# A change to a kernel

A Trainium2 kernel in raw Bass. Each change is traced through the code before it is run; then its result is given, and at the end why.

## The inputs

From the reference program:

~~~python
kernel_name = 'mk_cond_resid_d2_seqx_r2_b13ec0'
~~~

The reference program's inputs, by name, type and shape:

~~~text
x: float32 [8, 1024, 512]
cond_512: float32 [8, 256]
L0_cond_weight: float32 [512, 512]
L0_cond_bias: float32 [512]
L0_cond_affine_w: float32 [512, 256]
L0_cond_affine_b: float32 [512]
L1_cond_k_aff_w: float32 [512, 256]
L1_cond_k_aff_b: float32 [512]
L1_cond_k_w: float32 [512, 512]
L1_cond_k_b: float32 [512]
L1_cond_o_aff_w: float32 [512, 256]
L1_cond_o_aff_b: float32 [512]
L1_cond_o_w: float32 [512, 512]
L1_cond_o_b: float32 [512]
~~~

## The kernel

This version passes the check below. Parts that the changes do not touch are left out, as marked.

~~~python
from contextlib import ExitStack
import concourse.bass as bass
from concourse import mybir
F32 = mybir.dt.float32
F32R = mybir.dt.float32r
ALU = mybir.AluOpType
ACT = mybir.ActivationFunctionType
AX_X = mybir.AxisListType.X
P = 128
HEADS = 16
EPS = 1e-8
CLAMP = 256.0
DMA = 16
def build(nc, xT, condT, wT, affT, aff_b, lin_b, block_ones, token_mask, head_diag, dim_eye, outT):
    F, NT = xT.shape
    SD, B = condT.shape
    HD = F // HEADS
    KB = F // P
    SB = SD // P
    HR = P // HD
    T = 256
    N = NT // T
    PER_BATCH = NT // B // T
    R = P // HD
    TB = T // R
    TG = P // HEADS
    NG = T // TG
    QS = 8
    CT = 4
    PB = 512 // P
    NPB = QS // PB
    DEPTH = 4
    NX1 = DEPTH + 2
    FIRST_LOOP = DEPTH + 2
# ... lines 35 to 41 stand in the diff
    xT_v = xT.rearrange("(k p) t -> p k t", p=P)
    outT_v = outT.rearrange("(k p) t -> p k t", p=P)
    with ExitStack() as ctx:
        def sb(name, shape, dt=F32):
            return ctx.enter_context(nc.sbuf_tensor(name, [P] + shape, dt))
        def ps(name, shape):
            return ctx.enter_context(nc.psum_tensor(name, [P] + shape, F32))
        def sem(name):
            return ctx.enter_context(nc.semaphore(name))
        w_hi = [sb(f"w_hi{l}", [KB, F], F32R) for l in range(3)]
        w_lo = [sb(f"w_lo{l}", [KB, F], F32R) for l in range(3)]
        style = [sb(f"style{l}", [KB, B]) for l in range(3)]
        style_sq = [sb(f"style_sq{l}", [KB, HD]) for l in range(3)]
        style_t = sb("style_t", [KB, HD])
        demod = [sb(f"demod{l}", [KB, B]) for l in range(3)]
        norm = [sb(f"norm{l}", [KB, HD]) for l in range(3)]
        norm_t = sb("norm_t", [KB, HD])
        affb_sb = [sb(f"affb{l}", [KB]) for l in range(3)]
        bias_sb = [sb(f"bias{l}", [KB]) for l in range(3)]
        cond_sb = sb("cond", [SB, HD])
# ... lines 62 to 64 left out
        x_sb = sb("x", [2, KB, T])
        x1_sb = sb("x1", [NX1, KB, T])
        x_hi, x_lo = sb("x_hi", [2, KB, T], F32R), sb("x_lo", [2, KB, T], F32R)
# ... lines 68 to 82 left out
        y_hi, y_lo = sb("y_hi", [2, KB, T], F32R), sb("y_lo", [2, KB, T], F32R)
        o_sb = sb("o", [2, KB, T])
# ... lines 85 to 91 left out
        def sums_of(c):
            return x_sb[:, c % 2] if c in (N - 4, N - 3) else o_sb[:, c % 2]
        k_dram = nc.dram_tensor("k_turned", (2, F, T), F32).ap()
        v_dram = nc.dram_tensor("v_turned", (2, P, TB * HEADS), F32).ap()
        y_dram = nc.dram_tensor("y_turned", (2, F, T), F32).ap()
# ... lines 97 to 99 left out
            return [flat[:, h * a * b:(h + 1) * a * b].rearrange("p (a b) -> p a b", a=a) for h in range(n)]
        aff_v = [halves(t, SB, F, 1)[0] for t in (o_sb[:, 0], y_sb[:, :, :, :], yr_sb[:, :, :])]
        w_raw = halves(p_bd[:, :, :, :], KB, F) + halves(v_sb[:, :, :, :], KB, F, 1)
        w_sq = [halves(t, KB, F, 1)[0] for t in (x1_sb[:, 1:3], kx_sb[:, :], o_sb[:, :])]
        parts = (KB, 2, 2)
        lin_ps = ps("lin_ps", [NLB, 512])
        s_ps = ps("s_ps", [2, 512])
        y_ps = ps("y_ps", [NPB, 512])
# ... lines 108 to 113 stand in the diff
        k_out_landed, k_in_landed = sem("k_out_landed"), sem("k_in_landed")
        y_out_landed, y_in_landed = sem("y_out_landed"), sem("y_in_landed")
        y_last_landed = [sem(f"y_last_landed{h}") for h in range(2)]
        st_o = [sem(f"st_o{i}") for i in range(2)]
        st_x = [sem(f"st_x{i}") for i in range(2)]
        g_eps, g_pad, g_warm, g_zero = sem("g_eps"), sem("g_pad"), sem("g_warm"), sem("g_zero")
        g_kbd, a_kbd, v_kbd = sem("g_kbd"), sem("a_kbd"), sem("v_kbd")
        v_odd = sem("v_odd")
        pe_style, v_stt, v_style = sem("pe_style"), sem("v_stt"), sem("v_style")
        v_ssq, a_wsq = sem("v_ssq"), sem("a_wsq")
        pe_norm, a_norm, v_nt, v_demod = sem("pe_norm"), sem("a_norm"), sem("v_nt"), sem("v_demod")
        a_whi, v_wlo = sem("a_whi"), sem("v_wlo")
        pe_lin, a_lin = sem("pe_lin"), sem("a_lin")
        a_xhi, v_xlo = sem("a_xhi"), sem("v_xlo")
        v_clip, v_x1 = sem("v_clip"), sem("v_x1")
        a_x1hi, v_x1lo = sem("a_x1hi"), sem("v_x1lo")
        v_krhs, v_v = sem("v_krhs"), sem("v_v")
        pe_s, a_even, v_sc = sem("pe_s"), sem("a_even"), sem("v_sc")
        v_max, v_sub, a_exp = sem("v_max"), sem("v_sub"), sem("a_exp")
        v_sum, v_rcp, v_prob, v_pt = sem("v_sum"), sem("v_rcp"), sem("v_prob"), sem("v_pt")
        v_pbd, a_pbd = sem("v_pbd"), sem("a_pbd")
        pe_pv, a_y = sem("pe_pv"), sem("a_y")
        a_yhi, v_ylo = sem("a_yhi"), sem("v_ylo")
        v_out = sem("v_out")
        def blocks(l, c, ms=range(KB)):
            return [("lin", l, c, m) for m in ms]
        def one(step, c):
            return [(step, c)]
        def split_done(l, h):
            return sum(parts[:l]) + h + 1
        last = N - 1
# ... lines 145 to 153 stand in the diff
            + blocks(K, 3) + blocks(L0, 5) + one("scores", 2) + one("pv", 1)
            + blocks(K, 4) + blocks(O, 0) + one("scores", 3) + one("pv", 2)
            + blocks(K, 5) + blocks(O, 1) + one("scores", 4) + one("pv", 3))
        pe_program += [step for i in range(FIRST_LOOP, last - 1) for step in pe_steps(i)]
        pe_program += (
            blocks(L0, last - 1) + blocks(L0, last) + blocks(K, last - 1) + one("pv", last - 3) + one("scores", last - 2)
            + blocks(K, last) + blocks(O, last - 5, [0, 1]) + one("scores", last - 1) + blocks(O, last - 5, [2, 3])
            + one("pv", last - 2) + blocks(O, last - 4, [0]) + one("scores", last) + blocks(O, last - 4, [1, 2, 3])
            + one("pv", last - 1) + blocks(O, last - 3) + one("pv", last) + blocks(O, last - 2) + blocks(O, last - 1)
            + blocks(O, last))
        block_no = {}
        for step in pe_program:
            if step[0] == "lin":
# ... lines 167 to 172 left out
        @block.sync
        def _(sp):
            def load_first_x(h):
                ks = slice(h * KB // 2, (h + 1) * KB // 2)
                sp.dma_start(x_sb[:, 0, ks], xT_v[:, ks, 0:T]).then_inc(ld_x0[h], DMA)
            def load_x(c):
                if c >= 2:
                    sp.wait_ge(v_x1, 2 * (c - 1))
# ... lines 181 to 186 stand in the diff
                ks = slice(h * KB // parts[l], (h + 1) * KB // parts[l])
                sp.dma_start(w_raw[l][:, ks], wT[l].rearrange("(k p) f -> p k f", p=P)[:, ks]).then_inc(
                    ld_w[l][h], DMA)
            def k_to_dram(c):
                sp.wait_ge(a_lin, done(K, c, KB - 1))
                if c >= 2:
                    sp.wait_ge(k_in_landed, DMA * HR * (c - 1))
                sp.dma_start(k_dram[c % 2].rearrange("(k p) t -> p k t", p=P), kx_sb[:, c % 2]).then_inc(
                    k_out_landed, DMA)
            def k_blocks_to_dram(c, ms):
                sp.wait_ge(k_in_landed, DMA * HR * (c - 1))
                for m in ms:
                    sp.wait_ge(a_lin, done(K, c, m))
                    sp.dma_start(k_dram[c % 2].rearrange("(k p) t -> p k t", p=P)[:, m], kx_sb[:, c % 2, m]
                                 ).then_inc(k_out_landed, DMA)
            def k_from_dram(c):
                sp.wait_ge(k_out_landed, DMA * k_transfers(c))
                if c:
                    sp.wait_ge(v_krhs, c)
                for r in range(R):
                    t0 = (r % 2 * 2 + r // 2) * TB
                    sp.dma_start(k_st[HD * r:HD * (r + 1)],
                                 k_dram[c % 2].rearrange("(n d) t -> d n t", d=HD)[:, :, t0:t0 + TB]
                                 ).then_inc(k_in_landed, DMA)
            def v_to_dram(c):
                sp.wait_ge(v_krhs, c + 1)
                if c >= 2:
                    sp.wait_ge(v_in_landed, DMA * CT * (c - 1))
                sp.dma_start(v_dram[c % 2], k_rhs[:, :, :].rearrange("p w n -> p (w n)")).then_inc(v_out_landed, DMA)
            def v_from_dram(c):
                sp.wait_ge(v_out_landed, DMA * (c + 1))
                if c:
                    sp.wait_ge(v_v, c)
                src = v_dram[c % 2].rearrange("(r d) (c s) -> d r c s", d=HD, c=CT)
                for ct in range(CT):
                    sp.dma_start(k_v[HD * ct:HD * (ct + 1)].rearrange("p r x n -> p r (x n)"),
                                 src[:, :, ct]).then_inc(v_in_landed, DMA)
            def y_to_dram(c, js=range(HR)):
                sp.wait_ge(a_y, 2 * (c + 1))
                if c >= 2:
                    sp.wait_ge(y_in_landed, DMA * (c - 1))
                for j in js:
                    sp.dma_start(y_dram[c % 2].rearrange("(n d) t -> d n t", d=HD)[:, :, j * TB:(j + 1) * TB],
                                 y_sb[HD * j:HD * (j + 1), :, :, :].rearrange("p n l s -> p n (l s)")
                                 ).then_inc(y_out_landed, DMA)
            def y_from_dram(c):
                sp.wait_ge(y_out_landed, DMA * HR * (c + 1))
                if c:
                    sp.wait_ge(a_yhi, 2 * c)
                    sp.wait_ge(v_ylo, 2 * c)
                sp.dma_start(yr_sb[:], y_dram[c % 2].rearrange("(k p) t -> p k t", p=P)).then_inc(y_in_landed, DMA)
            def last_y_from_dram():
                sp.wait_ge(y_out_landed, DMA * HR * N)
                sp.wait_ge(k_out_landed, DMA * k_transfers(last - 1))
                for h in range(2):
                    ks = slice(h * KB // 2, (h + 1) * KB // 2)
                    sp.dma_start(yr_last[:, ks], y_dram[last % 2].rearrange("(k p) t -> p k t", p=P)[:, ks]).then_inc(
                        y_last_landed[h], DMA)
            def store(c, h, parts):
                ks = slice(h * KB // parts, (h + 1) * KB // parts)
# ... lines 247 to 259 stand in the diff
            sp.dma_start(tok_mask[:], token_mask).then_inc(ld_small, DMA)
            for l in (K, O):
                load_affine(l)
                load_affine_bias(l)
                for h in range(parts[l]):
                    load_weights(l, h)
            load_x(2)
            load_x(3)
# ... lines 268 to 280 left out
            y_to_dram(0)
# ... lines 282 to 297 left out
            for i in range(FIRST_LOOP, last - 1):
# ... lines 299 to 301 left out
                y_to_dram(i - 3)
# ... lines 303 to 309 left out
            y_to_dram(last - 4)
# ... lines 311 to 313 left out
            v_to_dram(last - 2)
            k_blocks_to_dram(last - 1, range(1, KB))
            k_from_dram(last - 1)
            v_from_dram(last - 2)
            k_blocks_to_dram(last, range(KB))
            v_to_dram(last - 1)
            k_from_dram(last)
            y_to_dram(last - 3)
# ... lines 322 to 329 stand in the diff
            y_to_dram(last, range(HR // 2))
            store(last - 5, 0, 1)
            store(last - 4, 0, 1)
            last_y_from_dram()
            store(last - 3, 0, 1)
            store(last - 2, 0, 1)
            store(last - 1, 0, 1)
            for h in range(2):
                store(last, h, 2)
            for b in range(2):
                sp.wait_ge(st_o[b], DMA * (len(range(b, N, 2)) - 1 + (b == last % 2)))
                sp.wait_ge(st_x[b], DMA)
        @block.gpsimd
        def _(pool):
            pool.memset(p_turned[:, 0:TG, :], 0.0).then_inc(g_warm, 1)
            pool.memset(cond_sb[:, :, B:HD], 0.0).then_inc(g_pad, 1)
            for l in range(3):
                pool.memset(style_sq[l][:, :, B:HD], 0.0).then_inc(g_pad, 1)
            pool.memset(eps_sb[:, :], EPS).then_inc(g_eps, 1)
            pool.memset(k_bd[:, :, :, :], 0.0).then_inc(g_zero, 1)
            def spread_k(c):
                pool.wait_ge(v_krhs, c + 1)
                for r in range(POOL_GROUPS if c < last else 1):
                    pool.tensor_copy(k_bd[HD * r:HD * (r + 1), r], k_rhs[HD * r:HD * (r + 1)]).then_inc(g_kbd, 1)
            pool.wait_ge(g_zero, 1)
            for c in range(N):
                spread_k(c)
        @block.tensor
        def _(pe):
            def operands(l, c):
                if l == K:
                    return x1_parts(c)
                return (x_hi[:, c % 2], x_lo[:, c % 2]) if l == L0 else (y_hi[:, c % 2], y_lo[:, c % 2])
# ... lines 363 to 370 stand in the diff
                        h = k // (KB // 2)
                        pe.wait_ge(split[l][0], 2 * c + h + 1)
                        pe.wait_ge(split[l][1], 2 * c + h + 1)
                    if m == 0 and c == 0 and k * parts[l] % KB == 0:
                        pe.wait_ge(a_whi, split_done(l, k * parts[l] // KB))
# ... lines 376 to 381 stand in the diff
                                mm.then_inc(pe_lin, 1)
            def warm(n):
                pe.wait_ge(g_warm, 1)
                idle = p_turned[:, 0:TG, :].rearrange("p g h -> p (g h)")
                for _ in range(n):
# ... lines 387 to 404 stand in the diff
                    for j in range(4):
                        mm = pe.matmul(y_ps[HD * j:HD * (j + 1), 1, l * P:(l + 1) * P], style_sq[l][:, k, :],
                                       columns_turned(w_sq[l], k)[:, j], start=(k == 0), stop=(k == KB - 1))
                mm.then_inc(pe_norm, 1)
            def scores(c):
                if c < last:
                    pe.wait_ge(g_kbd, POOL_GROUPS * (c + 1))
# ... lines 412 to 418 left out
                for x in range(2):
                    for q in range(QS // 2):
                        for ct in range(CT):
                            w = (ct * 2 + x) * QS + 2 * q
                            mm = pe.matmul(s_ps[HD * ct:HD * (ct + 1), x, q * P:(q + 1) * P],
# ... lines 424 to 426 left out
                mm.then_inc(pe_s, 1)
            def pv(c):
# ... lines 429 to 435 left out
                for q in range(QS):
                    for j in range(4):
                        hi, x = j // 2, j % 2
                        grp = ((x * QS // 2 + q // 2) * 2 + hi) * 2 + q % 2
                        mm = pe.matmul(y_ps[HD * j:HD * (j + 1), q // PB, (q % PB) * P:(q % PB + 1) * P],
                                       v_sb[:, c % 2, j * QS + q],
                                       p_bd[:, grp].rearrange("p t h -> p (t h)"), start=True, stop=True)
                mm.then_inc(pe_pv, 1)
            stages = {"warm": warm, "lin": linear, "styles": styles, "norms": norms, "scores": scores, "pv": pv}
# ... lines 445 to 447 left out
        def _(act):
            evacuated = []
            def evacuate(l, c, m, out):
# ... lines 451 to 454 left out
                if c == 0 and m == 0:
                    act.wait_ge(v_demod, l + 1)
                src = lin_ps[:, block_no[(l, c, m)] % NLB, 0:T]
                if l == O:
                    src = src.rearrange("p (j l s) -> p j l s", j=4, l=2)
                act.activation(out, src, ACT.Identity, bias=bias_sb[l][:, m:m + 1],
                               scale=demod[l][:, m, b:b + 1]).then_inc(a_lin, 1)
# ... lines 462 to 468 stand in the diff
            def x_hi_of(c, h):
                if c == 0:
                    act.wait_ge(ld_x0[h], DMA)
                else:
                    act.wait_ge(ld_x[c % 2], DMA * (c // 2 + c % 2))
                if c >= 2:
                    act.wait_ge(pe_lin, done(L0, c - 2, KB - 1))
                hi_part(L0, c, h, x_hi[:, c % 2], x_sb[:, c % 2], a_xhi)
            def weights_hi(l, h):
                ks = slice(h * KB // parts[l], (h + 1) * KB // parts[l])
                act.wait_ge(ld_w[l][h], DMA)
                act.activation(w_hi[l][:, ks], w_raw[l][:, ks], ACT.Copy).then_inc(a_whi, 1)
            def weights_squared(l):
                act.activation(w_sq[l], w_raw[l], ACT.Square).then_inc(a_wsq, 1)
            def roots(l):
                act.wait_ge(pe_norm, l + 1)
                act.activation(norm[l][:].rearrange("p m b -> p (m b)"), y_ps[:, 1, l * P:(l + 1) * P], ACT.Sqrt,
# ... lines 486 to 497 stand in the diff
            x_hi_of(1, 1)
            act.wait_ge(g_eps, 1)
            roots(L0)
            act.wait_ge(ld_small, DMA * SMALL)
            def x1_hi_of(c, h):
                if c and h == 0:
                    act.wait_ge(pe_lin, done(K, c - 1, KB - 1) if c < last else done(L0, last - 1, KB - 1))
                act.wait_ge(v_x1, 2 * c + h + 1)
                hi_part(K, c, h, x1_parts(c)[0], x1_sb[:, c % NX1], a_x1hi)
            def y_hi_of(c, h):
# ... lines 508 to 511 left out
                if c >= 2:
                    act.wait_ge(pe_lin, done(O, c - 2, KB - 1))
                hi_part(O, c, h, y_hi[:, c % 2], results_of(c), a_yhi)
            def even_scores(c):
                if c == 0:
                    act.wait_ge(v_wlo, split_done(O, 1))
# ... lines 518 to 521 left out
                act.activation(sc[:], s_ps[:, :, :].rearrange("p x (g o n) -> p (x g) o n", o=2, n=HEADS)[:, :, 0],
                               ACT.Copy, scale=odd_mask[:, 0:1]).then_inc(a_even, 1)
            def evacuate_y(c, l):
# ... lines 525 to 537 left out
            def exponentials(c):
                act.wait_ge(v_sub, c + 1)
                act.activation(sc[:], sc[:], ACT.Exp, scale=SCALE).then_inc(a_exp, 1)
            def spread_some(c, t):
# ... lines 542 to 545 left out
            def copy_keys(c):
# ... lines 547 to 549 left out
                for r in range(POOL_GROUPS if c < last else 2, R):
                    act.activation(k_bd[HD * r:HD * (r + 1), r], k_rhs[HD * r:HD * (r + 1)], ACT.Copy).then_inc(a_kbd, 1)
            def l0_out(c, m):
                if m == 0 and c >= NX1:
                    act.wait_ge(v_out, 2 * (c - NX1 + 1))
                evacuate(L0, c, m, x1_sb[:, c % NX1, m])
            def k_out(c, m):
                if m == 0 and c >= 2:
                    act.wait_ge(k_out_landed, DMA * (c - 1))
                evacuate(K, c, m, kx_sb[:, c % 2, m])
            def o_out(c, m):
                if m == 0 and c in (last - 3, last - 2):
                    act.wait_ge(v_x1, 2 * (c + 3))
                elif m == 0 and c >= 2:
                    act.wait_ge(st_o[c % 2], DMA * (c // 2 if c < last - 1 else last // 2 - 1))
                evacuate(O, c, m, sums_of(c)[:, m].rearrange("p (l j s) -> p j l s", l=2, j=4))
            def act_steps(i):
                c0, c1, c2, c3, c4 = range(i, i - 5, -1)
                return [
                    (c2, even_scores), (c0, l0_out, 0), (c2, exponentials), (c0, l0_out, 1), (c0, l0_out, 2),
                    (c0, x1_hi_of, 0), (c0, l0_out, 3), (c4, o_out, 0), (c0, x1_hi_of, 1), (c2, spread_some, 0),
                    (c4, o_out, 1), (c2, spread_some, 1), (i + 1, x_hi_of, 0), (c4, o_out, 2), (c2, spread_some, 2),
                    (i + 1, x_hi_of, 1), (c4, o_out, 3), (c2, spread_some, 3), (c1, copy_keys), (c0, k_out, 0),
                    (c3, y_hi_of, 0), (c0, k_out, 1), (c3, y_hi_of, 1), (c0, k_out, 2), (c0, k_out, 3),
# ... lines 574 to 611 stand in the diff
                (last - 5, o_out, 2), (last - 1, exponentials), (last - 5, o_out, 3), (last, copy_keys),
                (last - 2, evacuate_y, 0), (last - 2, evacuate_y, 1), (last - 1, spread_some, 0), (last, even_scores),
                (last - 1, spread_some, 1), (last - 1, spread_some, 2), (last - 1, spread_some, 3),
                (last - 3, y_hi_of, 0), (last - 3, y_hi_of, 1), (last, exponentials), (last - 4, o_out, 0),
                (last - 4, o_out, 1), (last - 4, o_out, 2), (last - 4, o_out, 3), (last - 1, evacuate_y, 0),
                (last - 1, evacuate_y, 1), (last, spread_some, 0), (last, spread_some, 1), (last, spread_some, 2),
                (last, spread_some, 3), (last - 3, o_out, 0), (last - 3, o_out, 1), (last - 2, y_hi_of, 0),
                (last - 2, y_hi_of, 1), (last - 3, o_out, 2), (last - 3, o_out, 3), (last, evacuate_y, 0),
                (last, evacuate_y, 1), (last, results_to_dram), (last - 2, o_out, 0), (last - 2, o_out, 1),
                (last - 1, y_hi_of, 0), (last - 1, y_hi_of, 1), (last - 2, o_out, 2), (last - 2, o_out, 3),
                (last - 1, o_out, 0), (last - 1, o_out, 1), (last, y_hi_of, 0), (last, y_hi_of, 1),
                (last - 1, o_out, 2), (last - 1, o_out, 3), (last, o_out, 0), (last, o_out, 1), (last, o_out, 2),
                (last, o_out, 3)]
# ... lines 625 to 627 left out
        def _(dve):
            def lo_part(l, c, h, out, src, hi, made, raised):
                b = c // PER_BATCH
                dve.wait_ge(made, 2 * c + h + 1)
                for k in range(h * KB // 2, (h + 1) * KB // 2):
                    v = dve.scalar_tensor_tensor(out=out[:, k], in0=src[:, k], scalar=style[l][:, k, b:b + 1],
                                                 in1=hi[:, k], op0=ALU.mult, op1=ALU.subtract)
                v.then_inc(raised, 1)
            def x_lo_of(c, h):
                lo_part(L0, c, h, x_lo[:, c % 2], x_sb[:, c % 2], x_hi[:, c % 2], a_xhi, v_xlo)
            def x1_lo_of(c, h):
# ... lines 639 to 654 stand in the diff
                dve.tensor_tensor(w_lo[l][:, ks], w_raw[l][:, ks], w_hi[l][:, ks], ALU.subtract).then_inc(v_wlo, 1)
            def demod_of(l):
                dve.wait_ge(a_norm, l + 1)
                dve.transpose(norm_t[:].rearrange("p m b -> p (m b)"),
# ... lines 659 to 667 stand in the diff
            weights_lo(L0, 3)
            x_lo_of(1, 0)
            demod_of(L0)
            x_lo_of(1, 1)
            dve.wait_ge(ld_small, DMA * SMALL)
            dve.tensor_reduce(out=odd_mask[:], in_=tok_mask[:].rearrange("p (a o) -> p o a", o=2), axis=AX_X,
                              op=ALU.add).then_inc(v_odd, 1)
            def turn_k(c):
# ... lines 676 to 681 left out
            def copy_last_keys(c):
                dve.wait_ge(v_krhs, c + 1)
                dve.tensor_copy(k_bd[HD:2 * HD, 1], k_rhs[HD:2 * HD]).then_inc(v_kbd, 1)
            def turn_v(c):
                if c == 0:
                    dve.wait_ge(a_wsq, 3)
                    dve.wait_ge(v_wlo, split_done(O, 1))
# ... lines 689 to 695 left out
            def make_x1(c, h):
                x1h = x1_sb[:, c % NX1, h * half:(h + 1) * half]
                dve.wait_ge(a_lin, done(L0, c, (h + 1) * half - 1))
                dve.tensor_scalar(x1h, x1h, CLAMP, -CLAMP, ALU.min, ALU.max).then_inc(v_clip, 1)
                dve.wait_ge(v_clip, 2 * c + h + 1)
                dve.tensor_tensor(x1h, x1h, x_sb[:, c % 2, h * half:(h + 1) * half], ALU.add).then_inc(v_x1, 1)
            def merge_scores(c):
                dve.wait_ge(a_even, c + 1)
                odd = s_ps[:, :, :].rearrange("p x (g o n) -> p (x g) o n", o=2, n=HEADS)[:, :, 1]
                dve.scalar_tensor_tensor(out=sc[:], in0=odd, scalar=odd_mask[:, 1:2], in1=sc[:],
                                         op0=ALU.mult, op1=ALU.add).then_inc(v_sc, 1)
            def subtract_maxima(c):
# ... lines 708 to 712 left out
            def finish(c, h):
                oh = sums_of(c)[:, h * half:(h + 1) * half]
                dve.wait_ge(a_lin, done(O, c, (h + 1) * half - 1))
                dve.tensor_tensor(oh, oh, x1_sb[:, c % NX1, h * half:(h + 1) * half], ALU.add).then_inc(v_out, 1)
            half = KB // 2
            def sums(c):
# ... lines 719 to 722 left out
            def normalise(c):
                dve.wait_ge(v_rcp, c + 1)
                dve.tensor_tensor(sc[:], sc[:], rcp[:].unsqueeze(2).to_broadcast([P, NG, HEADS]),
                                  ALU.mult).then_inc(v_prob, 1)
# ... lines 727 to 732 left out
            def spread_probabilities(c):
                dve.wait_ge(v_pt, c + 1)
                dve.wait_ge(pe_pv, c)
                for t in range(TG // 2):
                    v = dve.tensor_scalar(p_bd[:, :, t, :], p_turned[:], tok_mask[:, t:t + 1], None, ALU.mult)
                v.then_inc(v_pbd, 1)
            def dve_steps(i):
                c0, c1, c2, c3, c4 = range(i, i - 5, -1)
                return [
                    (c2, merge_scores), (c2, subtract_maxima), (c0, make_x1, 0), (c2, sums), (c2, normalise),
                    (c0, make_x1, 1), (c0, x1_lo_of, 0), (c0, x1_lo_of, 1), (c2, spread_probabilities), (c1, turn_k),
# ... lines 744 to 762 stand in the diff
            dve_tail = [
                (last - 3, merge_scores), (last - 3, subtract_maxima), (last, x_lo_of, 0), (last, x_lo_of, 1),
# ... lines 765 to 772 stand in the diff
                (last - 3, y_lo_of, 0), (last - 3, y_lo_of, 1), (last, sums), (last, normalise),
                (last, spread_probabilities), (last, turn_v), (last - 2, y_lo_of, 0), (last - 2, y_lo_of, 1),
                (last - 5, finish, 0), (last - 5, finish, 1), (last - 4, finish, 0), (last - 4, finish, 1),
                (last - 1, y_lo_of, 0), (last - 1, y_lo_of, 1), (last - 3, finish, 0), (last - 3, finish, 1),
                (last - 2, finish, 0), (last, y_lo_of, 0), (last, y_lo_of, 1), (last - 2, finish, 1),
                (last - 1, finish, 0), (last - 1, finish, 1), (last, finish, 0), (last, finish, 1)]
            for c, step, *args in dve_head + [s for i in range(FIRST_LOOP, last - 1) for s in dve_steps(i)] + dve_tail:
                step(c, *args)
# ... lines 781 to 784 left out
def kernel(**inputs):
# ... lines 786 to 789 left out
    B, L, F = x.shape
    part = np.arange(P)
    cols = lambda v: np.ascontiguousarray(np.asarray(v).reshape(F // P, P).T)
    turned = lambda a: np.ascontiguousarray(np.asarray(a).T)
    arrays = {"xT": turned(x.reshape(B * L, F)), "condT": turned(inputs["cond_512"])}
    for l, (w, aw, ab, b) in enumerate(_LAYERS):
        arrays[f"wT{l}"], arrays[f"affT{l}"] = turned(inputs[w]), turned(inputs[aw])
        arrays[f"aff_b{l}"], arrays[f"lin_b{l}"] = cols(inputs[ab]), cols(inputs[b])
    HD = F // HEADS
# ... lines 799 to 810 left out
~~~

## The check

Each version is built for the chip and then run in the instruction-level simulator with its race detector on. The run must end, and the outputs must be finite and agree with the reference within bounds. A version can fail by a data race, a semaphore race, a deadlock, NaN or inf, wrong values, a read of memory that it has not written, or a refusal by the build. The simulator fills memory that was never written with NaN and refuses most reads of bytes that still belong to an earlier tile.

## Change 1, to the kernel above

~~~diff
--- before.py
+++ after.py
@@ -35,7 +35,7 @@
     NLB = 4
     GAIN = (float(SD) ** -0.5, 1.0, 1.0)
     SCALE = float(HD) ** -0.5
-    WARM_STYLES, WARM_L0 = 9, 15
+    WARM_STYLES, WARM_HALF, WARM_L0 = 9, 4, 11
     POOL_GROUPS = 3
     L0, K, O = range(3)
     assert HR == R == CT == 4 and TG == 8 and NG == 32 and TB == 2 * CT * QS
@@ -108,6 +108,7 @@
         ld_w = [[sem(f"ld_w{l}_{h}") for h in range(parts[l])] for l in range(3)]
         ld_cond, ld_small = sem("ld_cond"), sem("ld_small")
         ld_aff = [sem(f"ld_aff{l}") for l in range(3)]
+        ld_aff0 = [sem(f"ld_aff0_{h}") for h in range(2)]
         ld_x = [sem(f"ld_x{i}") for i in range(2)]
         ld_x0 = [sem(f"ld_x0_{h}") for h in range(2)]
         v_out_landed, v_in_landed = sem("v_out_landed"), sem("v_in_landed")
@@ -145,9 +146,10 @@
         def pe_steps(i):
             return blocks(L0, i) + blocks(O, i - 4) + blocks(K, i) + one("pv", i - 2) + one("scores", i - 1)
         pe_program = (
-            [("warm", WARM_STYLES)] + one("styles", L0) + [("warm", WARM_L0)]
-            + [("lin", L0, 0, 0, KB, 0, 3)] + one("norms", L0) + [("lin", L0, 0, 0, KB, 3, KB)] + one("styles", K)
-            + blocks(L0, 1) + blocks(K, 0, [0, 1]) + one("norms", K) + blocks(K, 0, [2, 3]) + one("styles", O)
+            [("warm", WARM_STYLES), ("styles", L0, 0), ("warm", WARM_HALF), ("styles", L0, 1), ("warm", WARM_L0)]
+            + [("lin", L0, 0, 0, KB, 0, 3)] + one("norms", L0) + [("lin", L0, 0, 0, KB, 3, KB), ("styles", K, 0), ("styles", K, 1)]
+            + blocks(L0, 1) + [("lin", K, 0, 0, KB, 0, 3)] + one("norms", K)
+            + [("lin", K, 0, 0, KB, 3, KB), ("styles", O, 0), ("styles", O, 1)]
             + blocks(L0, 2) + blocks(K, 1) + one("norms", O) + blocks(L0, 3)
             + one("scores", 0)
             + blocks(K, 2) + blocks(L0, 4) + one("scores", 1) + one("pv", 0)
@@ -181,6 +183,10 @@
                 sp.dma_start(x_sb[:, c % 2], xT_v[:, :, c * T:(c + 1) * T]).then_inc(ld_x[c % 2], DMA)
             def load_affine(l):
                 sp.dma_start(aff_v[l], affT[l].rearrange("(s p) f -> p s f", p=P)).then_inc(ld_aff[l], DMA)
+            def load_first_affine(h):
+                fs = slice(h * F // 2, (h + 1) * F // 2)
+                sp.dma_start(aff_v[L0][:, :, fs], affT[L0].rearrange("(s p) f -> p s f", p=P)[:, :, fs]).then_inc(
+                    ld_aff0[h], DMA)
             def load_affine_bias(l):
                 sp.dma_start(affb_sb[l][:], aff_b[l]).then_inc(ld_aff[l], DMA)
             def load_weights(l, h):
@@ -247,13 +253,13 @@
                 sp.wait_ge(v_out, 2 * c + 2 * (h + 1) // parts)
                 sp.dma_start(outT_v[:, ks, c * T:(c + 1) * T], sums_of(c)[:, ks]).then_inc(
                     st_x[c % 2] if c in (last - 3, last - 2) else st_o[c % 2], DMA)
-            load_affine(L0)
+            load_first_affine(0)
             sp.dma_start(cond_sb[:, :, 0:B], condT.rearrange("(s p) b -> p s b", p=P)).then_inc(ld_cond, DMA)
             load_affine_bias(L0)
-            for h in range(2):
-                load_first_x(h)
-                load_weights(L0, 2 * h)
-                load_weights(L0, 2 * h + 1)
+            load_first_affine(1)
+            load_first_x(1)
+            load_weights(L0, 2)
+            load_weights(L0, 3)
             load_x(1)
             for l in range(3):
                 sp.dma_start(bias_sb[l][:], lin_b[l]).then_inc(ld_small, DMA)
@@ -322,8 +328,8 @@
             v_from_dram(last - 1)
             v_to_dram(last)
             y_from_dram(last - 3)
+            y_to_dram(last - 2)
             v_from_dram(last)
-            y_to_dram(last - 2)
             y_from_dram(last - 2)
             y_to_dram(last - 1)
             y_from_dram(last - 1)
@@ -363,8 +369,6 @@
             split = {L0: (a_xhi, v_xlo), K: (a_x1hi, v_x1lo), O: (a_yhi, v_ylo)}
             def linear(l, c, m, width=1, first=0, end=KB):
                 n = block_no[(l, c, m)]
-                if n >= NLB:
-                    pe.wait_ge(a_lin, n - NLB + 1)
                 hi, lo = operands(l, c)
                 for k in range(first, end):
                     if m == 0 and k in (0, KB // 2):
@@ -376,6 +380,8 @@
                         pe.wait_ge(v_wlo, split_done(l, k * parts[l] // KB))
                     for q, (w, r) in enumerate(((w_hi[l], hi), (w_hi[l], lo), (w_lo[l], hi))):
                         for j in range(width):
+                            if k == 0 and q == 0 and n + j >= NLB:
+                                pe.wait_ge(a_lin, n + j - NLB + 1)
                             mm = pe.matmul(lin_ps[:, (n + j) % NLB, 0:T], w[:, k, (m + j) * P:(m + j + 1) * P],
                                            r[:, k, :], start=(k == 0 and q == 0), stop=(k == KB - 1 and q == 2))
                             if k == KB - 1 and q == 2:
@@ -387,18 +393,22 @@
                     pe.matmul(s_ps[:, 0, 0:P], idle, idle, start=True, stop=True)
             def columns_turned(t, k):
                 return t[:, k].rearrange("p (m j i) -> p j m i", j=4, i=HD)
-            def styles(l):
-                pe.wait_ge(ld_aff[l], DMA * 2)
-                if l == 0:
+            def styles(l, h):
+                if l == L0:
+                    pe.wait_ge(ld_aff0[h], DMA)
+                elif h == 0:
+                    pe.wait_ge(ld_aff[l], DMA * 2)
+                if l == L0 and h == 0:
                     pe.wait_ge(ld_cond, DMA)
                     pe.wait_ge(g_pad, 1)
+                ms, f = slice(h * KB // 2, (h + 1) * KB // 2), l * P + h * P // 2
                 for s in range(SB):
                     for j in range(4):
-                        mm = pe.matmul(y_ps[HD * j:HD * (j + 1), 0, l * P:(l + 1) * P], cond_sb[:, s, :],
-                                       columns_turned(aff_v[l], s)[:, j], start=(s == 0), stop=(s == SB - 1))
+                        mm = pe.matmul(y_ps[HD * j:HD * (j + 1), 0, f:f + P // 2], cond_sb[:, s, :],
+                                       columns_turned(aff_v[l], s)[:, j, ms], start=(s == 0), stop=(s == SB - 1))
                 mm.then_inc(pe_style, 1)
             def norms(l):
-                pe.wait_ge(v_ssq, l + 1)
+                pe.wait_ge(v_ssq, 2 * (l + 1))
                 pe.wait_ge(a_wsq, l + 1)
                 pe.wait_ge(g_pad, l + 2)
                 for k in range(KB):
@@ -462,7 +472,7 @@
             def hi_part(l, c, h, out, src, raised):
                 b = c // PER_BATCH
                 if c == 0:
-                    act.wait_ge(v_style, l + 1)
+                    act.wait_ge(v_style, 2 * l + h + 1)
                 for k in range(h * KB // 2, (h + 1) * KB // 2):
                     a = act.activation(out[:, k], src[:, k], ACT.Copy, scale=style[l][:, k, b:b + 1])
                 a.then_inc(raised, 1)
@@ -486,12 +496,16 @@
                                bias=eps_sb[:, 0:1]).then_inc(a_norm, 1)
                 if l == O:
                     act.preload_act_table_set("natural_log_exp_and_others")
+            first_x = xT_v[:, 0:KB // 2, 0:T]
+            act.dma_start(x_sb[:, 0, 0:KB // 2], first_x).then_inc(ld_x0[0], DMA)
+            for k in range(KB // 2):
+                act.dma_start(w_raw[L0][:, k], wT[L0][k * P:(k + 1) * P]).then_inc(ld_w[L0][k], DMA)
             act.preload_act_table_set("sqrt_and_others")
+            weights_hi(L0, 0)
             x_hi_of(0, 0)
-            weights_hi(L0, 0)
             weights_hi(L0, 1)
+            weights_hi(L0, 2)
             x_hi_of(0, 1)
-            weights_hi(L0, 2)
             weights_hi(L0, 3)
             weights_squared(L0)
             x_hi_of(1, 0)
@@ -574,38 +588,37 @@
                     (c2, evacuate_y, 0), (c2, evacuate_y, 1)]
             act_head = [
                 (0, l0_out, 0), (0, l0_out, 1), (0, l0_out, 2), (0, l0_out, 3), (K, weights_hi, 0), (0, x1_hi_of, 0),
-                (K, weights_hi, 1), (0, x1_hi_of, 1), (1, l0_out, 0), (1, l0_out, 1), (K, weights_squared),
-                (1, l0_out, 2), (1, l0_out, 3), (K, roots), (2, x_hi_of, 0), (2, x_hi_of, 1), (0, k_out, 0),
-                (0, k_out, 1), (0, k_out, 2), (0, k_out, 3), (O, weights_hi, 0), (2, l0_out, 0), (1, x1_hi_of, 0),
-                (2, l0_out, 1), (1, x1_hi_of, 1), (2, l0_out, 2), (O, weights_hi, 1), (2, l0_out, 3),
-                (O, weights_squared), (3, x_hi_of, 0), (1, k_out, 0), (3, x_hi_of, 1), (1, k_out, 1), (1, k_out, 2),
-                (1, k_out, 3), (O, roots), (2, x1_hi_of, 0), (2, x1_hi_of, 1), (0, copy_keys), (3, l0_out, 0),
-                (3, l0_out, 1), (3, l0_out, 2), (3, l0_out, 3), (4, x_hi_of, 0), (4, x_hi_of, 1), (0, even_scores),
-                (2, k_out, 0), (2, k_out, 1), (0, exponentials), (2, k_out, 2), (1, copy_keys), (2, k_out, 3),
-                (3, x1_hi_of, 0), (3, x1_hi_of, 1), (0, spread_some, 0), (4, l0_out, 0), (0, spread_some, 1),
-                (0, spread_some, 2), (4, l0_out, 1), (0, spread_some, 3), (4, l0_out, 2), (4, l0_out, 3),
-                (5, x_hi_of, 0), (5, x_hi_of, 1), (1, even_scores), (0, evacuate_y, 0), (0, evacuate_y, 1),
-                (3, k_out, 0), (1, exponentials), (2, copy_keys), (3, k_out, 1), (3, k_out, 2), (3, k_out, 3),
-                (1, spread_some, 0), (4, x1_hi_of, 0), (1, spread_some, 1), (5, l0_out, 0), (4, x1_hi_of, 1),
-                (1, spread_some, 2), (5, l0_out, 1), (1, spread_some, 3), (5, l0_out, 2), (5, l0_out, 3),
-                (0, y_hi_of, 0), (0, y_hi_of, 1), (2, even_scores), (6, x_hi_of, 0), (6, x_hi_of, 1),
-                (1, evacuate_y, 0), (1, evacuate_y, 1), (4, k_out, 0), (2, exponentials), (4, k_out, 1),
-                (3, copy_keys), (4, k_out, 2), (2, spread_some, 0), (2, spread_some, 1), (4, k_out, 3),
-                (2, spread_some, 2), (2, spread_some, 3), (5, x1_hi_of, 0), (5, x1_hi_of, 1), (0, o_out, 0),
-                (0, o_out, 1), (0, o_out, 2), (0, o_out, 3), (3, even_scores), (2, evacuate_y, 0), (2, evacuate_y, 1),
-                (3, exponentials), (1, y_hi_of, 0), (1, y_hi_of, 1), (5, k_out, 0), (5, k_out, 1),
-                (3, spread_some, 0), (5, k_out, 2), (3, spread_some, 1), (5, k_out, 3), (3, spread_some, 2),
-                (3, spread_some, 3), (4, copy_keys), (1, o_out, 0), (1, o_out, 1), (1, o_out, 2), (1, o_out, 3),
-                (2, y_hi_of, 0), (2, y_hi_of, 1), (3, evacuate_y, 0), (3, evacuate_y, 1)]
+                (K, weights_hi, 1), (0, x1_hi_of, 1), (1, l0_out, 0), (1, l0_out, 1), (1, l0_out, 2), (1, l0_out, 3),
+                (K, weights_squared), (2, x_hi_of, 0), (2, x_hi_of, 1), (K, roots), (0, k_out, 0), (0, k_out, 1),
+                (0, k_out, 2), (0, k_out, 3), (O, weights_hi, 0), (2, l0_out, 0), (1, x1_hi_of, 0), (2, l0_out, 1),
+                (1, x1_hi_of, 1), (2, l0_out, 2), (O, weights_hi, 1), (2, l0_out, 3), (O, weights_squared),
+                (3, x_hi_of, 0), (1, k_out, 0), (3, x_hi_of, 1), (1, k_out, 1), (1, k_out, 2), (1, k_out, 3),
+                (O, roots), (2, x1_hi_of, 0), (2, x1_hi_of, 1), (0, copy_keys), (3, l0_out, 0), (3, l0_out, 1),
+                (3, l0_out, 2), (3, l0_out, 3), (4, x_hi_of, 0), (4, x_hi_of, 1), (0, even_scores), (2, k_out, 0),
+                (2, k_out, 1), (0, exponentials), (2, k_out, 2), (1, copy_keys), (2, k_out, 3), (3, x1_hi_of, 0),
+                (3, x1_hi_of, 1), (0, spread_some, 0), (4, l0_out, 0), (0, spread_some, 1), (0, spread_some, 2),
+                (4, l0_out, 1), (0, spread_some, 3), (4, l0_out, 2), (4, l0_out, 3), (5, x_hi_of, 0), (5, x_hi_of, 1),
+                (1, even_scores), (0, evacuate_y, 0), (0, evacuate_y, 1), (3, k_out, 0), (1, exponentials),
+                (2, copy_keys), (3, k_out, 1), (3, k_out, 2), (3, k_out, 3), (1, spread_some, 0), (4, x1_hi_of, 0),
+                (1, spread_some, 1), (5, l0_out, 0), (4, x1_hi_of, 1), (1, spread_some, 2), (5, l0_out, 1),
+                (1, spread_some, 3), (5, l0_out, 2), (5, l0_out, 3), (0, y_hi_of, 0), (0, y_hi_of, 1),
+                (2, even_scores), (6, x_hi_of, 0), (6, x_hi_of, 1), (1, evacuate_y, 0), (1, evacuate_y, 1),
+                (4, k_out, 0), (2, exponentials), (4, k_out, 1), (3, copy_keys), (4, k_out, 2), (2, spread_some, 0),
+                (2, spread_some, 1), (4, k_out, 3), (2, spread_some, 2), (2, spread_some, 3), (5, x1_hi_of, 0),
+                (5, x1_hi_of, 1), (0, o_out, 0), (0, o_out, 1), (0, o_out, 2), (0, o_out, 3), (3, even_scores),
+                (2, evacuate_y, 0), (2, evacuate_y, 1), (3, exponentials), (1, y_hi_of, 0), (1, y_hi_of, 1),
+                (5, k_out, 0), (5, k_out, 1), (3, spread_some, 0), (5, k_out, 2), (3, spread_some, 1), (5, k_out, 3),
+                (3, spread_some, 2), (3, spread_some, 3), (4, copy_keys), (1, o_out, 0), (1, o_out, 1), (1, o_out, 2),
+                (1, o_out, 3), (2, y_hi_of, 0), (2, y_hi_of, 1), (3, evacuate_y, 0), (3, evacuate_y, 1)]
             act_tail = [
                 (last - 3, even_scores), (last, x_hi_of, 0), (last, x_hi_of, 1), (last - 1, l0_out, 0),
                 (last - 3, exponentials), (last - 1, l0_out, 1), (last - 1, l0_out, 2), (last - 1, x1_hi_of, 0),
                 (last - 1, l0_out, 3), (last - 1, x1_hi_of, 1), (last, l0_out, 0), (last, l0_out, 1),
                 (last, l0_out, 2), (last - 3, spread_some, 0), (last, l0_out, 3), (last - 3, spread_some, 1),
                 (last - 3, spread_some, 2), (last - 3, spread_some, 3), (last - 1, k_out, 0), (last, x1_hi_of, 0),
-                (last - 1, k_out, 1), (last - 2, copy_keys), (last - 1, k_out, 2), (last - 4, y_hi_of, 0),
-                (last - 4, y_hi_of, 1), (last - 1, k_out, 3), (last, x1_hi_of, 1), (last - 3, evacuate_y, 0),
-                (last - 3, evacuate_y, 1), (last - 2, even_scores), (last, k_out, 0), (last, k_out, 1),
+                (last - 1, k_out, 1), (last - 1, k_out, 2), (last - 2, copy_keys), (last - 1, k_out, 3),
+                (last, x1_hi_of, 1), (last - 3, evacuate_y, 0), (last - 3, evacuate_y, 1), (last - 2, even_scores),
+                (last - 4, y_hi_of, 0), (last - 4, y_hi_of, 1), (last, k_out, 0), (last, k_out, 1),
                 (last - 2, exponentials), (last, k_out, 2), (last, k_out, 3), (last - 1, copy_keys),
                 (last - 5, o_out, 0), (last - 2, spread_some, 0), (last - 2, spread_some, 1),
                 (last - 2, spread_some, 2), (last - 1, even_scores), (last - 2, spread_some, 3), (last - 5, o_out, 1),
@@ -639,16 +652,19 @@
                 lo_part(K, c, h, x1_parts(c)[1], x1_sb[:, c % NX1], x1_parts(c)[0], a_x1hi, v_x1lo)
             def y_lo_of(c, h):
                 lo_part(O, c, h, y_lo[:, c % 2], results_of(c), y_hi[:, c % 2], a_yhi, v_ylo)
-            def style_of(l):
-                dve.wait_ge(pe_style, l + 1)
-                dve.transpose(style_t[:].rearrange("p m b -> p (m b)"), y_ps[:, 0, l * P:(l + 1) * P]).then_inc(v_stt, 1)
-                dve.wait_ge(v_stt, l + 1)
+            def style_of(l, h):
+                n, ms, f = 2 * l + h + 1, slice(h * KB // 2, (h + 1) * KB // 2), l * P + h * P // 2
+                dve.wait_ge(pe_style, n)
+                if n == 1:
+                    dve.wait_ge(ld_aff[l], DMA)
+                dve.transpose(style_t[:, ms].rearrange("p m b -> p (m b)"), y_ps[:, 0, f:f + P // 2]).then_inc(v_stt, 1)
+                dve.wait_ge(v_stt, n)
                 dve.scalar_tensor_tensor(
-                    out=style[l][:], in0=style_t[:, :, 0:B], scalar=GAIN[l],
-                    in1=affb_sb[l][:].unsqueeze(2).to_broadcast([P, KB, B]),
+                    out=style[l][:, ms], in0=style_t[:, ms, 0:B], scalar=GAIN[l],
+                    in1=affb_sb[l][:, ms].unsqueeze(2).to_broadcast([P, KB // 2, B]),
                     op0=ALU.mult, op1=ALU.add).then_inc(v_style, 1)
-                dve.wait_ge(v_style, l + 1)
-                dve.tensor_tensor(style_sq[l][:, :, 0:B], style[l][:], style[l][:], ALU.mult).then_inc(v_ssq, 1)
+                dve.wait_ge(v_style, n)
+                dve.tensor_tensor(style_sq[l][:, ms, 0:B], style[l][:, ms], style[l][:, ms], ALU.mult).then_inc(v_ssq, 1)
             def weights_lo(l, h):
                 ks = slice(h * KB // parts[l], (h + 1) * KB // parts[l])
                 dve.wait_ge(a_whi, split_done(l, h))
@@ -659,9 +675,10 @@
                               norm[l][:].rearrange("p m b -> p (m b)")).then_inc(v_nt, 1)
                 dve.wait_ge(v_nt, l + 1)
                 dve.reciprocal(demod[l][:], norm_t[:, :, 0:B]).then_inc(v_demod, 1)
-            style_of(L0)
+            style_of(L0, 0)
+            weights_lo(L0, 0)
             x_lo_of(0, 0)
-            weights_lo(L0, 0)
+            style_of(L0, 1)
             weights_lo(L0, 1)
             x_lo_of(0, 1)
             weights_lo(L0, 2)
@@ -744,19 +761,19 @@
                     (c2, turn_v), (i + 1, x_lo_of, 0), (i + 1, x_lo_of, 1), (c4, finish, 0), (c4, finish, 1),
                     (c3, y_lo_of, 0), (c3, y_lo_of, 1)]
             dve_head = [
-                (K, style_of), (0, make_x1, 0), (0, make_x1, 1), (K, weights_lo, 0), (0, x1_lo_of, 0),
-                (K, weights_lo, 1), (0, x1_lo_of, 1), (1, make_x1, 0), (1, make_x1, 1), (K, demod_of),
-                (2, x_lo_of, 0), (2, x_lo_of, 1), (O, style_of), (1, x1_lo_of, 0), (1, x1_lo_of, 1), (2, make_x1, 0),
-                (O, weights_lo, 0), (2, make_x1, 1), (3, x_lo_of, 0), (3, x_lo_of, 1), (0, turn_k),
-                (O, weights_lo, 1), (2, x1_lo_of, 0), (2, x1_lo_of, 1), (O, demod_of), (3, make_x1, 0),
-                (3, make_x1, 1), (4, x_lo_of, 0), (4, x_lo_of, 1), (0, merge_scores), (0, subtract_maxima),
-                (1, turn_k), (0, sums), (0, normalise), (0, turn_v), (0, spread_probabilities), (3, x1_lo_of, 0),
-                (3, x1_lo_of, 1), (4, make_x1, 0), (4, make_x1, 1), (1, merge_scores), (1, subtract_maxima),
-                (5, x_lo_of, 0), (5, x_lo_of, 1), (2, turn_k), (1, sums), (1, normalise), (1, turn_v),
-                (1, spread_probabilities), (4, x1_lo_of, 0), (4, x1_lo_of, 1), (5, make_x1, 0), (5, make_x1, 1),
-                (0, y_lo_of, 0), (0, y_lo_of, 1), (2, merge_scores), (2, subtract_maxima), (3, turn_k), (2, sums),
-                (2, normalise), (2, turn_v), (2, spread_probabilities), (5, x1_lo_of, 0), (5, x1_lo_of, 1),
-                (6, x_lo_of, 0), (6, x_lo_of, 1), (0, finish, 0), (0, finish, 1), (3, merge_scores),
+                (K, style_of, 0), (K, style_of, 1), (0, make_x1, 0), (0, make_x1, 1), (K, weights_lo, 0),
+                (0, x1_lo_of, 0), (K, weights_lo, 1), (0, x1_lo_of, 1), (1, make_x1, 0), (1, make_x1, 1),
+                (2, x_lo_of, 0), (2, x_lo_of, 1), (K, demod_of), (O, style_of, 0), (O, style_of, 1), (1, x1_lo_of, 0),
+                (1, x1_lo_of, 1), (2, make_x1, 0), (O, weights_lo, 0), (2, make_x1, 1), (3, x_lo_of, 0),
+                (3, x_lo_of, 1), (0, turn_k), (O, weights_lo, 1), (2, x1_lo_of, 0), (2, x1_lo_of, 1), (O, demod_of),
+                (3, make_x1, 0), (3, make_x1, 1), (4, x_lo_of, 0), (4, x_lo_of, 1), (0, merge_scores),
+                (0, subtract_maxima), (1, turn_k), (0, sums), (0, normalise), (0, turn_v), (0, spread_probabilities),
+                (3, x1_lo_of, 0), (3, x1_lo_of, 1), (4, make_x1, 0), (4, make_x1, 1), (1, merge_scores),
+                (1, subtract_maxima), (5, x_lo_of, 0), (5, x_lo_of, 1), (2, turn_k), (1, sums), (1, normalise),
+                (1, turn_v), (1, spread_probabilities), (4, x1_lo_of, 0), (4, x1_lo_of, 1), (5, make_x1, 0),
+                (5, make_x1, 1), (0, y_lo_of, 0), (0, y_lo_of, 1), (2, merge_scores), (2, subtract_maxima),
+                (3, turn_k), (2, sums), (2, normalise), (2, turn_v), (2, spread_probabilities), (5, x1_lo_of, 0),
+                (5, x1_lo_of, 1), (6, x_lo_of, 0), (6, x_lo_of, 1), (0, finish, 0), (0, finish, 1), (3, merge_scores),
                 (3, subtract_maxima), (3, sums), (1, y_lo_of, 0), (1, y_lo_of, 1), (3, normalise), (4, turn_k),
                 (3, turn_v), (3, spread_probabilities), (1, finish, 0), (1, finish, 1), (2, y_lo_of, 0),
                 (2, y_lo_of, 1)]
@@ -765,8 +782,8 @@
                 (last - 1, make_x1, 0), (last - 3, sums), (last - 1, make_x1, 1), (last - 1, x1_lo_of, 0),
                 (last - 1, x1_lo_of, 1), (last - 3, normalise), (last - 3, spread_probabilities), (last, make_x1, 0),
                 (last - 2, turn_k), (last - 3, turn_v), (last, make_x1, 1), (last, x1_lo_of, 0), (last, x1_lo_of, 1),
-                (last - 4, y_lo_of, 0), (last - 4, y_lo_of, 1), (last - 2, merge_scores), (last - 2, subtract_maxima),
-                (last - 2, sums), (last - 1, turn_k), (last - 2, turn_v), (last - 2, normalise),
+                (last - 2, merge_scores), (last - 2, subtract_maxima), (last - 4, y_lo_of, 0), (last - 4, y_lo_of, 1),
+                (last - 1, turn_k), (last - 2, sums), (last - 2, normalise), (last - 2, turn_v),
                 (last - 2, spread_probabilities), (last - 1, merge_scores), (last - 1, subtract_maxima),
                 (last, turn_k), (last, copy_last_keys), (last - 1, sums), (last - 1, normalise),
                 (last - 1, spread_probabilities), (last, merge_scores), (last, subtract_maxima), (last - 1, turn_v),
~~~

### Trace

1. The hunks, in order.
 - Constants: `WARM_HALF` is added and `WARM_L0` becomes 11.
 - Semaphores: `ld_aff0[0..1]` are added.
 - `pe_program`: `styles` splits into halves for each layer, and K block 0 becomes one four-wide `lin` around `norms`.
 - SP: `load_first_affine(h)` loads column halves of `aff_v[L0]`. The first half of x and weights 0 and 1 leave this queue, and `y_to_dram(last - 2)` moves above `v_from_dram(last)`.
 - `linear`: the bank wait becomes one per `j`.
 - `styles`/`norms`: half columns of `y_ps` bank 0, and `v_ssq` counts to `2 * (l + 1)`.
 - ACT: `hi_part` waits on `2 * l + h + 1`, ACT issues its own DMAs, and head and tail are reordered.
 - DVE: `style_of(l, h)`, and head and tail are reordered.

2. First loads. `load_first_affine(0)` fills columns 0 to F/2 and `load_first_affine(1)` the rest, each on its own semaphore. With HEADS 16 and HD 32, F is 512 and KB is 4, so half 0 is columns 0..255. `columns_turned(...)[:, j, ms]` with `ms` 0:2 reads m blocks 0 and 1, which are columns 0..255. `pe.wait_ge(ld_aff0[h], DMA)` covers those bytes. `ld_aff[L0]` now receives only the bias, 16, and `style_of` waits for 16 at n == 1. For K and O, affine plus bias give 32, which PE awaits at h == 0; DVE inherits this through `pe_style`. This closes.

3. ACT's DMAs. `parts` is (4, 2, 2), so `ld_w[L0]` has four semaphores. ACT raises 0 and 1 with `wT[L0][k * P:(k + 1) * P]`, and SP raises 2 and 3. `x_sb[:, 0, 0:2]` raises `ld_x0[0]`, and SP's `load_first_x(1)` raises `ld_x0[1]`. Each is raised once to 16, and the readers `weights_hi` and `x_hi_of` wait for 16. Every slice has one writer. An ACT-issued plain copy is legal HWDGE.

4. Style counts. PE raises `pe_style` to 1, 2 (L0), 3, 4 (K), 5, 6 (O). `style_of` uses n = 2l+h+1, the same numbers, for `v_stt` and `v_style`. `norms(l)` waits for `v_ssq` 2, 4, 6. `hi_part` for half h reads k in that half and waits for exactly that half's style. `lo_part` waits on the hi part, so the style is ordered before it too. The write to `style_t[:, ms]` for K half 0 follows the `v_style` 2 wait, so the earlier reader is done.

5. Does the startup order lock? ACT: `weights_hi(L0, 0)`, x_hi(0,0) (needs `v_style` 1), weights 1 and 2, x_hi(0,1) (needs 2). DVE: `style_of(L0, 0)`, `weights_lo(L0, 0)` (needs `a_whi` 1), x_lo(0,0), `style_of(L0, 1)`. PE runs styles 0, warm 4, styles 1 without any wait on DVE. No cycle.

6. `linear` and K block 0. L0 chunks 0 and 1 take n = 0..7, so K starts at 8. At k = 0, q = 0 the waits are `a_lin` 5, 6, 7, 8 for j = 0..3, each freeing its bank. ACT issues all of (1, l0_out) before `(K, weights_squared)`, and `(K, roots)` later. Before `norms(K)`, PE needs K weights, the x1 parts, `v_ssq` 4 and `a_wsq` 2, all placed ahead of `(K, roots)` and `demod_of`. The new x_hi(2, ·) before `roots` needs x chunk 2, whose load needs `v_x1` 2; DVE makes that from chunk 0. No cycle. A middle single block has width 1 and keeps the old wait value.

7. `norms` and bank 1. `norms(K)` could meet `roots(L0)` reading bank 1, but it waits `a_wsq` 2, and ACT does `(K, weights_squared)` after `roots(L0)` on a strict FIFO. O likewise follows `(K, roots)`. Closed.

8. Bank 0 of `y_ps`: can PE write while DVE reads it? PE writes `y_ps[HD * j:HD * (j + 1), 0, f:f + P // 2]` for all four j. DVE reads `y_ps[:, 0, f:f + P // 2]` after `pe_style` reaches n. Half 0 of K occupies columns 128..191 and half 1 columns 192..255, of one 2 KiB bank and the same four quadrants. `("styles", K, 0), ("styles", K, 1)` stand back to back on PE. `pe_style` = 3 releases DVE's transpose of half 0. PE's half 1 takes no wait at all for l = K, h = 1: the first branch needs L0, the second needs h == 0. So nothing orders PE's writes of columns 192..255 against DVE's read of 128..191. O has the same shape. In L0 the half-1 matmuls wait only for `ld_aff0[1]`, a DMA, after four warm matmuls in `s_ps`.

9. Do disjoint columns excuse this? The Trainium skill's PSUM page says two engines on one bank × quadrant raise `PSUM_COLLISION` even at disjoint columns, a TensorE write against a VectorE read included, and asks for guarding by bank. Before the change, each later `styles` followed a `norms` that waited for `v_ssq` of the preceding layer, so bank 0 was never shared. The halves remove that order between h = 0 and h = 1. Values are not at stake through the bits: half 0's group has finished before half 1's `start` clears them.

10. Other layers' bank 0 hand-over: styles(K) follows `norms(L0)` with `v_ssq` 2, styles(O) follows `norms(K)` with 4, and pv(0) follows `norms(O)` with 6. Only the pairs inside a layer are open.

11. Tail. `y_to_dram(last - 2)` needs `a_y` for last-2, hence pv(last-2) and turn_v(last-2). Their input is `v_from_dram(last - 2)`, issued earlier, so the move ahead of `v_from_dram(last)` makes no cycle. ACT's y_hi(last-4) now follows even_scores(last-2), which needs scores(last-2); PE runs that before any O(last-4) block. DVE's merge_scores(last-2) ahead of y_lo(last-4) matches that. turn_k(last-1) before sums(last-2) needs `k_from_dram(last - 1)`, issued before `v_from_dram(last - 2)`. The bodies of `turn_k` and `turn_v` are left out; their call order by c is unchanged.

12. Weighing. Counts, loads, operands and order of queues close. One fault remains: PE's second style half writes `y_ps` bank 0 while DVE may transpose the first half from the same bank and quadrants, with no semaphore between them, in all three layers; L0 meets it first. The bytes are disjoint, so a failure depends on the detector working per bank. The forecast is a PSUM bank conflict between the style matmuls and `dve.transpose`.

Verdict before the run: it fails with a data race (chance of passing: 30 in 100).

### Result

The version failed with a data race.

~~~text
PsumBankConflict: PSUM bank conflict (core 0): PE WRITE(y_ps) and the earlier DVE READ(y_ps) both use PSUM bank 6, partitions 0-31, and nothing orders them: the earlier instruction is DVE instruction #1 and engine PE is only synchronized with DVE instructions through #0.
Prior Instruction I-11437 : DVE StreamTranspose wait:S[ld_aff0]>=16 out=[dt.float32@style_t_set:[[128, 128], [1, 64]]] in=[dt.float32@y_ps_set:[[1024, 128], [1, 64]]]  update:S[v_stt]++1
Current Instruction I-1264 :  PE Matmult wait:S[ld_aff0_1]>=16 out=[dt.float32@y_ps_set+64:[[1024, 32], [1, 64]]] in=[dt.float32@o_set+256:[[2048, 128], [128, 2], [1, 32]], dt.float32@cond_set:[[64, 128], [1, 32]]] start_tensor_calc=True stop_tensor_calc=False tile_size=(128, 32) tile_position=(0, 0) 
~~~

## Trying a fix

Step 8 found this: PE's `Matmult` into `y_ps` +64 is `styles(L0, 1)`, behind `ld_aff0_1` only, against DVE's `StreamTranspose` of half 0 in bank 6. A `v_stt` wait before half 1 orders the pair in all three layers and keeps the halves.

~~~diff
--- before.py
+++ after.py
@@ -402,4 +402,6 @@
                     pe.wait_ge(ld_cond, DMA)
                     pe.wait_ge(g_pad, 1)
+                if h == 1:
+                    pe.wait_ge(v_stt, 2 * l + 1)
                 ms, f = slice(h * KB // 2, (h + 1) * KB // 2), l * P + h * P // 2
                 for s in range(SB):
~~~

The half-0 transpose raises `v_stt` to 1, 3 or 5, so half 1 writes only after that read. The risk is a cycle: before `style_of(K, 0)` and `style_of(O, 0)`, DVE needs only L0 and K work that PE issues ahead of those styles, and `norms` guards the next layer. The reordered lists rest partly on left-out waits, and a second fault may have been hidden there. Chance of passing: 82 in 100.

The patched version passed the check.

The patched version passes in the simulator and was not run on a chip. It cures the fault: the `v_stt` wait holds half 1 back from the bank until the transpose of half 0 has ended. It gives up that overlap, while DVE's later work on half 0 may still run beside PE's half 1. The failing run stopped at L0, so the wait for K and O was not tested alone. Half 1 of L0 in bank 1 of `s_ps`, with its transpose reading from there, could mend L0 instead.

## Why change 1 failed

The deciding rule is per bank × quadrant, not per address: the Trainium skill's PSUM page asks for that guard, and the detector applies it too. In the passing kernel each layer had one `styles`, and the next one followed a `norms` that waited for `v_ssq`, raised after the earlier transpose.

A chip could be harmed too: by that page an overlapping TensorE write and VectorE read raise `PSUM_COLLISION` and mostly return wrong data, even at disjoint columns. Whether they overlap in time here is not run.

The trace in hindsight. Step 8 decided it, and step 9 brought in the per-bank rule. Step 12 placed L0 first, as the message does.

The open doubt in step 12, whether the detector works per bank, is settled: it does, and it names partitions as well. The K and O pairs of step 8 have the same shape, but the failing run stopped before them; the patched version orders them with the same wait. Step 11 rested partly on left-out bodies such as `turn_v` and `evacuate_y`. The failing run says nothing of the tail; the patched version keeps the change's tail order and ends in the simulator.

To carry over. When one PSUM producer step is split into halves so that its reader can start early, check that the second half's matmuls use another bank or other quadrants, or wait for the reader of the first. Disjoint columns of one bank and quadrant do not separate TensorE from VectorE.
